# A change to a kernel

A Trainium2 kernel in raw Bass. Each change is traced through the code before it is run; then its result is given, and at the end why.

## The inputs

From the reference program:

~~~python
kernel_name = 'mk_vit_tower_cls_d1_tok_img1024_r4_9d7a92'
~~~

The reference program's inputs, by name, type and shape:

~~~text
x: float32 [64, 96, 96, 3]
cls_tok: float32 [1, 1, 256]
L0_tok_W_proj: float32 [256, 768]
L0_tok_b_proj: float32 [256]
L0_tok_pos_emb: float32 [36, 256]
L0_attn_W_qkv: float32 [256, 768]
L0_attn_b_qkv: float32 [768]
L0_attn_W_out: float32 [256, 256]
L0_attn_b_out: float32 [256]
L0_ffn_w1: float32 [1024, 256]
L0_ffn_conv_w: float32 [1024, 1, 3]
L0_ffn_conv_b: float32 [1024]
L0_ffn_w2: float32 [256, 1024]
~~~

## The kernel

This version passes the check below. Parts that the changes do not touch are left out, as marked.

~~~python
from contextlib import ExitStack
import numpy as np
import concourse.bass as bass
from concourse import mybir
F32 = mybir.dt.float32
BF16 = mybir.dt.bfloat16
ALU = mybir.AluOpType
ACT = mybir.ActivationFunctionType
AX = mybir.AxisListType
IMAGES, SIDE, CHANNELS = 64, 96, 3
PATCH = 16
GRID = SIDE // PATCH
TOKENS = GRID * GRID + 1
E = 256
HEADS = 16
DH = E // HEADS
HIDDEN = 1024
PATCH_DIM = PATCH * PATCH * CHANNELS
STRIP = PATCH * CHANNELS
LN_EPS = 1e-5
QUANT_EPS = 1e-5
QUANT_MAX = 127.0
ATTN_SCALE = E ** -0.5
ROUND = 12582912.0
P = 128
GI = 16
GROUPS = IMAGES // GI
GT = GI * TOKENS
HALF = GT // 2
HI = GI // 2
TILES = -(-GT // P)
ROWS = [min(P, GT - t * P) for t in range(TILES)]
BAND = GI * GRID
PC = PATCH_DIM // P
EC = E // P
HC = HIDDEN // P
PAIRS = GI // 2
SPAN = 64 + TOKENS
HH = HEADS // 2
TRI = 3
TK = TRI * TOKENS
NTRI = -(-HEADS // TRI)
DV = DH + 1
PITCH = TOKENS + 1
BANK = 512
XFILLS = 2 * PC
SIDE_POOL = (0, 2, 4, 6)
ROUND_ACT, ROUND_POOL = (1, 3, 5), (2, 4)
RING, HS_RING = 4, 3
QFILLS = 8
C_ID, C_ONE = 0, P
C_SUM = 2 * P
C_ALL = C_SUM + HEADS
def triple_start(j):
    return min(TRI * j, HEADS - TRI)
def slot(h):
    return h - triple_start(h // TRI)
def constants():
    c = np.zeros((P, C_ALL), np.float32)
    c[:, C_ID:C_ID + P] = np.eye(P)
    c[:, C_ONE:C_ONE + P] = 1.0
    for h in range(HEADS):
        c[slot(h) * TOKENS:(slot(h) + 1) * TOKENS, C_SUM + h] = 1.0
    return c
PER_GROUP = dict(
    x_left=8 * GRID, x_right=8 * GRID, xt_filled=XFILLS, xt_evac=XFILLS, patch_filled=TILES, h0_added=TILES,
    stats1=TILES, mv1=TILES, var1=TILES, rstd1=TILES, xn1=TILES, h0b=TILES, xnt_filled=TILES, xnt_evac=TILES,
    qk_filled=QFILLS, qk_evac=QFILLS, kb=16 * HH, v_filled=TILES, v_ready=TILES, v_stored=32, vblk=16 * HEADS,
    s_filled=PAIRS, mx=PAIRS, sub=PAIRS, probs=PAIRS, pt_filled=PAIRS, pt_evac=PAIRS,
    av_filled=PAIRS, rec=PAIRS, o_ready=PAIRS, ot_filled=PAIRS, ot_evac=PAIRS,
    op_filled=TILES, h1=TILES, stats2=TILES, mv2=TILES, var2=TILES, rstd2=TILES, xn2=TILES, am2=TILES,
    clip1=2, inv1=2, sc1=2, q1s=TILES, q1=TILES, q1t_filled=TILES, q1t_evac=TILES, dg1=TILES, rb_filled=TILES,
    rbc=1, g_filled=HC, hs=HC, acc0=HC, acc1=HC, side=len(SIDE_POOL), acc2_pool=len(SIDE_POOL), acc2=HC - len(SIDE_POOL), u=HC, mag=HC, amax=HC, amt_filled=1, am3=2, clip2=1, inv2=1,
    sc2=1, dg2=TILES, sb_filled=TILES, us=HC, q2=HC - len(ROUND_ACT) - len(ROUND_POOL), up_act=len(ROUND_ACT), q2_act=len(ROUND_ACT),
    up_pool=len(ROUND_POOL), q2_pool=len(ROUND_POOL), y_filled=TILES, out_ready=TILES, out_stored=16 * TILES,
)
CREDIT = dict(out_ready=1, out_stored=1)
def build(nc, x, cls_tok, w_proj, b_proj, pos, w_qkv, b_qkv, w_out, b_out, w1, conv_w, conv_b, w2, consts, out):
    ctx = ExitStack()
    with ctx:
        def sb(name, shape, dt=F32):
            return ctx.enter_context(nc.sbuf_tensor(name, shape, dt))
        def sem(name):
            return ctx.enter_context(nc.semaphore(name))
# ... lines 85 to 87 left out
        wpT = sb("wpT", [P, PC, E])
        wqkv = sb("wqkv", [P, EC, 3 * E])
        wout = sb("wout", [P, EC, E])
        t1 = sb("t1", [P, EC, HIDDEN], BF16)
        t2 = sb("t2", [P, HC, E], BF16)
        bqk = sb("bqk", [P, 4])
        bv = sb("bv", [P, E])
        bo = sb("bo", [P, E])
        cw = sb("cw", [P, HC, 3])
        cb = sb("cb", [P, HC])
        table = sb("table", [P, TILES, E])
        wstat = sb("wstat", [P, 12])
        xr = sb("xr", [BAND, GRID, PATCH_DIM])
        patT = sb("patT", [P, PC, GT])
        h0 = sb("h0", [P, TILES, E])
        st1 = sb("st1", [P, TILES, 6])
        mv1 = sb("mv1", [P, TILES, 2])
        small1 = sb("small1", [P, 3, TILES])
        xlnT = sb("xlnT", [P, EC, GT])
        qT = sb("qT", [P, EC, GT])
        kT = sb("kT", [P, EC, GT])
        kb = sb("kb", [P, EC, GI, HH, TOKENS])
        v = sb("v", [P, TILES, E])
        vblk = sb("vblk", [TK, GI, HEADS, DV])
        region = sb("region", [P, HC * GT])
        u = region[:, :].rearrange("p (c n) -> p c n", c=HC)
        probs = region[:, 0:3 * GT].rearrange("p (s h k) -> p s h k", s=3, h=HEADS)
        PTW = NTRI * SPAN
        pT = region[:, 3 * GT:3 * GT + 2 * PTW].rearrange("p (s j q) -> p s j q", s=2, j=NTRI)
        o_tok = region[:, 3 * GT + 2 * PTW:3 * GT + 2 * PTW + 2 * E].rearrange("p (s e) -> p s e", s=2)
        assert 3 * GT + 2 * PTW + 2 * E <= HC * GT
        mxb = sb("mxb", [P, 2, HEADS])
        recb = sb("recb", [P, 2, HEADS])
        oT = xlnT
        h1 = sb("h1", [P, TILES, E])
        st2 = sb("st2", [P, TILES, 6])
        mv2 = sb("mv2", [P, TILES, 2])
        small2 = sb("small2", [P, 7, TILES])
        xn2 = sb("xn2", [P, TILES, E])
        xn1 = xn2
        q1 = sb("q1", [P, 2, E], BF16)
        q1T = sb("q1T", [P, EC, GT], BF16)
        diag = sb("diag", [P, TILES, P])
        rbc = sb("rbc", [P, GT])
        hs = sb("hs", [P, HS_RING, GI * PITCH + 2])
        acc = sb("acc", [P, RING, GT])
        amax = sb("amax", [P, GT])
        small3 = sb("small3", [P, 4, TILES])
        q2 = sb("q2", [P, HC, GT], BF16)
        pt37 = xn2[0:TOKENS, 0:2, :]
        q2_flat = q2[:, :, :].rearrange("p c n -> p (c n)")
        wp_raw = q2_flat.bitcast(F32)[:, 0:2 * PATCH_DIM].rearrange("p (m k) -> p m k", m=2)
        w1_raw = region[:, 0:HC * E]
        w2_raw = region[:, HC * E:2 * HC * E]
        tern1 = q2_flat[:, 0:HC * E]
        tern2 = q2_flat[:, HC * E:2 * HC * E]
        ps = ctx.enter_context(nc.psum_tensor("ps", [P, 8 * BANK], F32))
        def bank(b, n=1):
            return ps[:, b * BANK:(b + n) * BANK]
        held = sem("held")
        vscr = nc.dram_tensor("vscr", [GT, E], F32).ap()
        tscr = nc.dram_tensor("tscr", [GT, E], F32).ap()
        S = {name: sem(name) for name in PER_GROUP}
        def upto(name, g, n=None):
            k = PER_GROUP[name]
            return g * k + (k if n is None else n) + CREDIT.get(name, 0)
        ld_cst, ld_wp, ld_w, ld_small, ld_tab, ld_w1, ld_w2 = (sem(n) for n in (
            "ld_cst", "ld_wp", "ld_w", "ld_small", "ld_tab", "ld_w1", "ld_w2"))
        tab_sum, tab_stored, tab_loaded, tab_zero = (sem(n) for n in ("tab_sum", "tab_stored", "tab_loaded", "tab_zero"))
        cleared, kb_cleared, wpt_filled, wpt_ready = (sem(n) for n in (
            "cleared", "kb_cleared", "wpt_filled", "wpt_ready"))
        w_abs, w_tot, w_mean, w_inv, w1_step, w2_step, tern, ternT_filled, ternT_ready = (sem(n) for n in (
            "w_abs", "w_tot", "w_mean", "w_inv", "w1_step", "w2_step", "tern", "ternT_filled", "ternT_ready"))
        identb_ready, vones, bv_scaled = sem("identb_ready"), sem("vones"), sem("bv_scaled")
        x_v = x.rearrange("(g b) (hp i) (wp j) c -> g wp (b hp) i (j c)", b=GI, i=PATCH, j=PATCH)
        out_v = out.rearrange("(g b) n e -> g (b n) e", b=GI)
        def pairs_of(t):
            return -(-(t * P + ROWS[t]) // (2 * TOKENS))
        def mid_order(with_front):
            order = []
            for s in range(PAIRS + 1):
                if s < PAIRS:
                    order.append(("scores", s))
                if s == 0:
                    order += [("qk_late", 6), ("qk_late", 7)]
                order += [("project", t) for t in range(2) if pairs_of(t) + 4 == s]
                if s >= 1:
                    order.append(("turn_probs", s - 1))
                if s < PAIRS:
                    order.append(("exp", s))
                order += [(k, s - d) for k, d in (("values", 2), ("turn_out", 3)) if s - d >= 0]
                if s == 0:
                    order += [("residual", t) for t in range(TILES)]
            order += [("pixels", 0), ("pixels", 1), ("values", 7), ("project", 2), ("norm2", 0), ("turn_out", 6),
                      ("pixels", 2), ("pixels", 3), ("pixels", 4), ("norm2", 1), ("project", 3), ("pixels", 5),
                      ("pixels", 6), ("turn_out", 7), ("norm2", 2), ("pixels", 7), ("pixels", 8), ("pixels", 9),
                      ("norm2", 3), ("project", 4), ("pixels", 10), ("pixels", 11)]
            return order if with_front else [(k, i) for k, i in order if k not in FRONT_STEPS]
        def back_order(with_front):
            first = range(TILES - 1)
            order = [("load_silu", 0), ("patch", 0), ("scale1", 0)] + [("diag1", t) for t in first]
            order += [("row_scale1", t) for t in first]
            order += [("quant1", 0), ("quant1", 1), ("norm2", 4), ("scale1", 1), ("diag1", 4), ("quant1", 2),
                      ("quant1", 3), ("row_scale1", 4), ("quant1", 4), ("rbc", 0), ("embed", 0), ("expand", 0),
                      ("expand", 1), ("patch", 1)]
            front = {0: [("norm1", 0), ("turn1", 0), ("embed", 1), ("patch", 2)],
                     1: [("norm1", 1), ("turn1", 1), ("embed", 2), ("patch", 3)],
                     2: [("norm1", 2), ("turn1", 2), ("embed", 3), ("patch", 4)],
                     3: [("norm1", 3), ("turn1", 3), ("embed", 4), ("qk", 0)],
                     4: [("norm1", 4), ("turn1", 4), ("qk", 1)],
                     5: [("qk", 2), ("qk", 3)],
                     6: [("vals", 0), ("vals", 1)],
                     7: [("keep_vals", 0), ("keep_vals", 1), ("vals", 2), ("vals", 3)],
                     8: [("keep_vals", 2), ("keep_vals", 3), ("vals", 4), ("qk", 4)],
                     9: [("keep_vals", 4), ("qk", 5)]}
            for c in range(HC + 3):
                if 2 <= c + 1 < HC:
                    order.append(("expand", c + 1))
                if c < HC:
                    order.append(("hidden", c))
                if 0 <= c - 1 < HC:
                    order.append(("conv", c - 1))
                order += front.get(c, [])
                order += [(k, c - d) for k, d in (("silu", 2), ("absmax", 3)) if 0 <= c - d < HC]
            order += [("turn_max", 0), ("scale2", 0)]
            order += [("diag2", t) for t in range(TILES)] + [("row_scale2", t) for t in range(TILES)]
            order += [("quant2", c) for c in range(HC)] + [("down", c) for c in range(HC)]
            order += [("result", t) for t in range(TILES)]
            return order if with_front else [(k, i) for k, i in order if k not in FRONT_STEPS]
        FRONT_STEPS = {"pixels", "patch", "embed", "norm1", "turn1", "qk", "vals", "keep_vals"}
        FRONT0 = [("pixels", i) for i in range(XFILLS)] + [
            ("patch", 0), ("patch", 1), ("embed", 0), ("patch", 2), ("embed", 1), ("norm1", 0), ("turn1", 0),
            ("patch", 3), ("embed", 2), ("norm1", 1), ("turn1", 1), ("patch", 4), ("embed", 3), ("norm1", 2),
            ("turn1", 2), ("embed", 4), ("norm1", 3), ("turn1", 3), ("qk", 0), ("norm1", 4), ("turn1", 4)]\
            + [("qk", i) for i in range(1, 4)] + [("w_sum", 0), ("w_sum", 1), ("w_scale", 0)]\
            + [(k, t) for t in range(TILES) for k in ("vals", "keep_vals")] + [("qk", 4), ("qk", 5), ("ternary", 0), ("ternary", 1)]\
            + [("turn_weights", 0)]
        def run(engine, steps):
            def play(order, g):
                for name, i in order:
                    if name in steps:
                        steps[name](g + 1 if name in FRONT_STEPS else g, i)
            play(FRONT0, -1)
            with engine.Fori(0, GROUPS - 1) as g:
                play(mid_order(True) + back_order(True), g)
            play(mid_order(False) + back_order(False), GROUPS - 1)
        QK = [(n, m) for m0 in (2, 0) for n in range(2) for m in (m0, m0 + 1)]
        def taps(c, k):
            return hs[:, c % HS_RING, k:k + GI * PITCH].rearrange("p (b n) -> p b n", b=GI)[:, :, 0:TOKENS]
        def wait_conv(engine, g, c):
            if c in SIDE_POOL:
                engine.wait_ge(S["acc2_pool"], upto("acc2_pool", g, SIDE_POOL.index(c) + 1))
            else:
                engine.wait_ge(S["acc2"], upto("acc2", g, sum(k not in SIDE_POOL for k in range(c + 1))))
        def hidden_bank(c):
            return 2 * ((c + 1) % 2)
        def project_at(t):
            return bank([7, 7, 2, 3, 7][t])[:, 0:E]
        def qk_bank(i):
            return bank(5 if i in (1, 3, 7) else 4)
        def down_at(t):
            return bank([6, 7, 5][t // 2])[:, (t % 2) * E:(t % 2 + 1) * E]
        block = ctx.enter_context(nc.Block())
        @block.sync
        def _(sp):
            def load_x(g):
                for wp in range(GRID):
                    sp.dma_start(xr[:, wp, :].rearrange("p (i k) -> p i k", i=PATCH), x_v[g, wp])\
                        .then_inc(S["x_left" if wp < GRID // 2 else "x_right"], 16)
            sp.dma_start(wp_raw, w_proj.rearrange("(m p) k -> p m k", p=P)).then_inc(ld_wp, 16)
            load_x(0)
            sp.wait_ge(tab_sum, 1)
            sp.dma_start(tscr.rearrange("(b n) e -> n b e", n=TOKENS),
                         pt37[:, 0:1, :].to_broadcast([TOKENS, GI, E])).then_inc(tab_stored, 16)
            sp.wait_ge(tab_stored, 16)
            full = (TILES - 1) * P
            sp.dma_start(table[:, 0:TILES - 1, :], tscr[0:full].rearrange("(t p) e -> p t e", p=P))\
                .then_inc(tab_loaded, 16)
            sp.dma_start(table[0:ROWS[-1], TILES - 1, :], tscr[full:GT]).then_inc(tab_loaded, 16)
            sp.dma_start(w1_raw.rearrange("p (c k) -> p c k", c=HC), w1.rearrange("(c p) k -> p c k", p=P))\
                .then_inc(ld_w1, 16)
            sp.dma_start(wqkv[:, :, :], w_qkv.rearrange("(m p) n -> p m n", p=P)).then_inc(ld_w, 16)
            sp.dma_start(wout[:, :, :], w_out.rearrange("(m p) n -> p m n", p=P)).then_inc(ld_w, 16)
            sp.dma_start(w2_raw.rearrange("p (m k) -> p m k", m=EC), w2.rearrange("(m p) k -> p m k", p=P))\
                .then_inc(ld_w2, 16)
            def keys(g, first):
                if not first:
                    sp.wait_ge(S["s_filled"], upto("s_filled", g, 0))
                    sp.sem_inc(held, 1)
                sp.wait_ge(S["qk_evac"], upto("qk_evac", g, 4))
                for h in range(HH):
                    rows = slice(h * DH, (h + 1) * DH)
                    sp.dma_start(kb[rows, :, :, h, :].rearrange("p m b k -> p (m b) k"),
                                 kT[rows, :, :].rearrange("p m (b k) -> p (m b) k", b=GI)).then_inc(S["kb"], 16)
            def values(g, first):
                sp.wait_ge(S["v_ready"], upto("v_ready", g))
                full = (TILES - 1) * P
                sp.dma_start(vscr[0:full].rearrange("(t p) e -> p t e", p=P), v[:, 0:TILES - 1, :])\
                    .then_inc(S["v_stored"], 16)
                sp.dma_start(vscr[full:GT], v[0:ROWS[-1], TILES - 1, :]).then_inc(S["v_stored"], 16)
                if not first:
                    sp.wait_ge(S["av_filled"], upto("av_filled", g, 0))
                    sp.sem_inc(held, 1)
                sp.wait_ge(S["v_stored"], upto("v_stored", g))
                for h in range(HEADS):
                    sp.dma_start(vblk[slot(h) * TOKENS:(slot(h) + 1) * TOKENS, :, h, 0:DH],
                                 vscr[:, h * DH:(h + 1) * DH].rearrange("(b k) d -> k b d", k=TOKENS))\
                        .then_inc(S["vblk"], 16)
            def outputs(g):
                for t in range(TILES):
                    sp.wait_ge(S["out_ready"], upto("out_ready", g, t + 1))
                    sp.dma_start(out_v[g, t * P:t * P + ROWS[t]], h1[0:ROWS[t], t, :])\
                        .then_inc(S["out_stored"], 16)
            sp.wait_ge(kb_cleared, 2)
            keys(0, True)
            values(0, True)
            with sp.Fori(0, GROUPS - 1) as g:
                sp.wait_ge(S["xt_filled"], upto("xt_filled", g))
                sp.sem_inc(held, 1)
                load_x(g + 1)
                keys(g + 1, False)
                values(g + 1, False)
                outputs(g)
            outputs(GROUPS - 1)
            sp.wait_ge(S["out_stored"], upto("out_stored", GROUPS - 1))
        @block.gpsimd
        def _(pool):
            for dst in (mv1[:, :, :], mv2[:, :, :], small2[:, :, :], small3[:, :, :]):
                pool.memset(dst, 1.0).then_inc(cleared, 1)
            pool.memset(patT[:, :, :], 0.0).then_inc(cleared, 1)
            pool.memset(small1[:, 2, :], -0.5).then_inc(cleared, 1)
            pool.memset(hs[:, :, :], 0.0).then_inc(cleared, 1)
            pool.memset(vblk[:, :, :, :], 0.0).then_inc(kb_cleared, 1)
            pool.memset(kb[:, :, :, :, :], 0.0).then_inc(kb_cleared, 1)
            pool.wait_ge(cleared, 7)
            pool.wait_ge(ld_cst, 16)
            pool.wait_ge(kb_cleared, 2)
            pool.tensor_scalar(vblk[:, :, :, DH],
                               cst[0:TK, C_SUM:C_ALL].unsqueeze(1).to_broadcast([TK, GI, HEADS]),
                               1.0, 0.0, ALU.mult, ALU.add).then_inc(vones, 1)
            def rstd1(g, t):
                pool.wait_ge(S["mv1"], upto("mv1", g, t + 1))
                pool.sem_inc(held, 1)
                pool.tensor_scalar(small1[:, 0, t:t + 1], mv1[:, t, 1:2], LN_EPS, 0.0, ALU.add, ALU.add).then_inc(S["var1"], 1)
                pool.wait_ge(S["var1"], upto("var1", g, t + 1))
                pool.tensor_tensor(small1[:, 1, t:t + 1], small1[:, 0, t:t + 1], small1[:, 2, t:t + 1], ALU.pow)\
                    .then_inc(S["rstd1"], 1)
            def residual(g, t):
                r = ROWS[t]
                pool.wait_ge(S["xn1"], upto("xn1", g, t + 1))
                pool.tensor_tensor(h0[0:r, t, :], h0[0:r, t, :], bo[0:r, :], ALU.add).then_inc(S["h0b"], 1)
            def rstd2(g, t):
                pool.wait_ge(S["mv2"], upto("mv2", g, t + 1))
                pool.sem_inc(held, 1)
                pool.tensor_scalar(small2[:, 0, t:t + 1], mv2[:, t, 1:2], LN_EPS, 0.0, ALU.add, ALU.add).then_inc(S["var2"], 1)
                pool.wait_ge(S["var2"], upto("var2", g, t + 1))
                pool.tensor_tensor(small2[:, 1, t:t + 1], small2[:, 0, t:t + 1], small1[:, 2, t:t + 1], ALU.pow)\
                    .then_inc(S["rstd2"], 1)
            def conv(g, c):
                if c in SIDE_POOL:
                    n = SIDE_POOL.index(c) + 1
                    a = acc[:, c % RING].rearrange("p (b n) -> p b n", b=GI)
                    pool.wait_ge(S["acc1"], upto("acc1", g, c + 1))
                    pool.sem_inc(held, 1)
                    pool.tensor_scalar(taps(c, 2), taps(c, 2), cw[:, c, 2:3], 1.0, ALU.mult, ALU.mult)\
                        .then_inc(S["side"], 1)
                    pool.wait_ge(S["side"], upto("side", g, n))
                    pool.tensor_tensor(a, taps(c, 2), a, ALU.add).then_inc(S["acc2_pool"], 1)
            def quant2(g, c):
                if c in ROUND_POOL:
                    n = ROUND_POOL.index(c) + 1
                    pool.wait_ge(S["us"], upto("us", g, c + 1))
                    pool.sem_inc(held, 1)
                    pool.tensor_scalar(u[:, c], u[:, c], 1.0, ROUND, ALU.mult, ALU.add).then_inc(S["up_pool"], 1)
                    pool.wait_ge(S["up_pool"], upto("up_pool", g, n))
                    pool.sem_inc(held, 1)
                    pool.tensor_scalar(q2[:, c], u[:, c], 1.0, -ROUND, ALU.mult, ALU.add)\
                        .then_inc(S["q2_pool"], 1)
            pool.wait_ge(ld_small, 16 * 6)
            run(pool, dict(conv=conv, quant2=quant2, embed=rstd1, residual=residual, project=rstd2))
        @block.scalar
        def _(act):
# ... lines 370 to 387 left out
            def pixels(g, f):
                w, c = divmod(f, PC)
                act.wait_ge(S["xt_filled"], upto("xt_filled", g, f + 1))
                dst = patT[:, c, :].rearrange("p (b n) -> p b n", b=GI)[:, :, 1:TOKENS]\
                    .rearrange("p b (h w) -> p w b h", w=GRID)
                act.activation(dst[:, 3 * w:3 * w + 3],
                               bank(4 + f % 2)[:, 0:3 * BAND].rearrange("p (w b h) -> p w b h", w=3, b=GI),
                               ACT.Copy).then_inc(S["xt_evac"], 1)
            def turn1(g, t):
                act.wait_ge(S["xnt_filled"], upto("xnt_filled", g, t + 1))
                r = ROWS[t]
                act.activation(xlnT[:, :, t * P:t * P + r],
                               bank(4 + t % 2)[:, 0:2 * P].rearrange("p (m q) -> p m q", m=2)[:, :, 0:r], ACT.Copy)\
                    .then_inc(S["xnt_evac"], 1)
            def qk(g, i):
                n, m = QK[i]
                act.wait_ge(S["qk_filled"], upto("qk_filled", g, i + 1))
                dst = qT if m < 2 else kT
                act.activation(dst[:, m % 2, n * HALF:(n + 1) * HALF], qk_bank(i)[:, 0:HALF], ACT.Identity,
                               bias=bqk[:, m:m + 1]).then_inc(S["qk_evac"], 1)
            def exp(g, p):
                act.wait_ge(S["sub"], upto("sub", g, p + 1))
                act.activation(probs[0:SPAN, p % 3], probs[0:SPAN, p % 3], ACT.Exp).then_inc(S["probs"], 1)
            def turn_probs(g, p):
                act.wait_ge(S["pt_filled"], upto("pt_filled", g, p + 1))
                if p >= 2:
                    act.wait_ge(S["av_filled"], upto("av_filled", g, p - 1))
                act.activation(pT[0:TK, p % 2].rearrange("p (a j) q -> p a j q", a=2),
                               bank(4, 2)[0:TK].rearrange("p (a c) -> p a c", a=2)[:, :, 0:3 * SPAN]
                               .rearrange("p a (j q) -> p a j q", j=3), ACT.Copy).then_inc(S["pt_evac"], 1)
            def turn_out(g, p):
                act.wait_ge(S["ot_filled"], upto("ot_filled", g, p + 1))
                for i in range(2):
                    col = (2 * p + i) * TOKENS
                    ins = act.activation(oT[:, :, col:col + TOKENS],
                                         bank(7)[:, 0:2 * P].rearrange("p (m q) -> p m q", m=2)
                                         [:, :, 64 * i:64 * i + TOKENS], ACT.Copy)
                ins.then_inc(S["ot_evac"], 1)
            def quant1(g, t):
                r = ROWS[t]
                if t in (0, TILES - 1):
                    act.wait_ge(S["sc1"], upto("sc1", g, 1 + t // (TILES - 1)))
                act.activation(xn2[0:r, t, :], xn2[0:r, t, :], ACT.Copy, scale=small2[0:r, 4, t:t + 1], bias=ROUND)\
                    .then_inc(S["q1s"], 1)
                if 1 <= t < TILES - 1:
                    turn_quant(g, t - 1)
                if t >= TILES - 2:
                    turn_quant(g, t)
            def turn_quant(g, t):
                r = ROWS[t]
                act.wait_ge(S["q1t_filled"], upto("q1t_filled", g, t + 1))
                act.activation(q1T[:, :, t * P:t * P + r],
                               bank(2 + t % 2)[:, 0:P].bitcast(BF16).rearrange("p (m q) -> p m q", m=2)[:, :, 0:r],
                               ACT.Copy).then_inc(S["q1t_evac"], 1)
            def rbc_copy(g, _):
                act.wait_ge(S["rb_filled"], upto("rb_filled", g))
                act.activation(rbc[:, :], bank(0, 2)[:, 0:GT], ACT.Copy).then_inc(S["rbc"], 1)
            def hidden(g, c):
                act.wait_ge(S["hs"], upto("hs", g, c + 1))
                if c >= RING:
                    act.wait_ge(S["amax"], upto("amax", g, c - RING + 1))
                act.activation(acc[:, c % RING].rearrange("p (b n) -> p b n", b=GI), taps(c, 1), ACT.Identity,
                               bias=cb[:, c:c + 1], scale=cw[:, c, 1:2]).then_inc(S["acc0"], 1)
            def silu(g, c):
                wait_conv(act, g, c)
                act.activation(u[:, c], acc[:, c % RING], ACT.Silu).then_inc(S["u"], 1)
                act.wait_ge(S["u"], upto("u", g, c + 1))
                act.activation(acc[:, c % RING], u[:, c], ACT.Abs).then_inc(S["mag"], 1)
            def quant2(g, c):
                if c in ROUND_ACT:
                    n = ROUND_ACT.index(c) + 1
                    act.wait_ge(S["us"], upto("us", g, c + 1))
                    act.activation(u[:, c], u[:, c], ACT.Copy, bias=ROUND).then_inc(S["up_act"], 1)
                    act.wait_ge(S["up_act"], upto("up_act", g, n))
                    act.activation(q2[:, c], u[:, c], ACT.Copy, bias=-ROUND).then_inc(S["q2_act"], 1)
            def load_silu(g, _):
                act.activation(wstat[:, 8:9], ident[:, 0:1], ACT.Silu)
            run(act, dict(pixels=pixels, turn1=turn1, qk=qk, qk_late=qk, exp=exp, turn_probs=turn_probs,
                          turn_out=turn_out, load_silu=load_silu, quant1=quant1, rbc=rbc_copy, hidden=hidden,
                          silu=silu, quant2=quant2))
        @block.tensor
        def _(pe):
            def transpose(dst, src):
                n = src.shape[0]
                idt = ident if src.dtype == F32 else identb
                return pe.transpose(dst, src, idt[0:n, 0:n])
            pe.wait_ge(ld_cst, 16)
            pe.wait_ge(ld_wp, 16)
            for k in range(3):
                for a in range(2):
                    for m in range(EC):
                        c = 2 * k + a
                        ins = transpose(bank(k)[:, a * E + m * P:a * E + (m + 1) * P],
                                        wp_raw[:, m, c * P:(c + 1) * P])
                ins.then_inc(wpt_filled, 1)
            def pixels(g, f):
                w, c = divmod(f, PC)
                if c == 0:
                    half = "x_right" if w else "x_left"
                    pe.wait_ge(S[half], upto(half, g))
                if f < 2 and not (isinstance(g, int) and g == 0):
                    pe.wait_ge(S["pt_evac"], upto("pt_evac", g, 0))
                if f >= 2:
                    pe.wait_ge(S["xt_evac"], upto("xt_evac", g, f - 1))
                for k in range(3):
                    ins = transpose(bank(4 + f % 2)[:, k * BAND:(k + 1) * BAND],
                                    xr[:, 3 * w + k, c * P:(c + 1) * P])
                ins.then_inc(S["xt_filled"], 1)
            def patch(g, t):
                if t == 0:
                    pe.wait_ge(wpt_ready, 3)
                    pe.wait_ge(S["xt_evac"], upto("xt_evac", g))
                if t == 1 and not (isinstance(g, int) and g == 0):
                    pe.wait_ge(S["h1"], upto("h1", g, 0))
                if t >= 2:
                    pe.wait_ge(S["h0_added"], upto("h0_added", g, t - 1))
                r = ROWS[t]
                for c in range(PC):
                    ins = pe.matmul(bank(6 + t % 2)[0:r, 0:E], patT[:, c, t * P:t * P + r], wpT[:, c, :],
                                    start=(c == 0), stop=(c == PC - 1))
                ins.then_inc(S["patch_filled"], 1)
            def turn1(g, t):
                r = ROWS[t]
                pe.wait_ge(S["xn1"], upto("xn1", g, t + 1))
                if t >= 2:
                    pe.wait_ge(S["xnt_evac"], upto("xnt_evac", g, t - 1))
                if t == TILES - 1:
                    pe.wait_ge(S["qk_evac"], upto("qk_evac", g, 1))
                for m in range(EC):
                    ins = transpose(bank(4 + t % 2)[:, m * P:m * P + r], xn1[0:r, t, m * P:(m + 1) * P])
                ins.then_inc(S["xnt_filled"], 1)
            def qk(g, i):
                n, m = QK[i]
                if i == 0:
                    if isinstance(g, int) and g == 0:
                        pe.wait_ge(ld_w, 32)
                    pe.wait_ge(S["xnt_evac"], upto("xnt_evac", g, -(-HALF // P)))
                if i == 1:
                    pe.wait_ge(S["xnt_evac"], upto("xnt_evac", g))
                if i >= 2:
                    pe.wait_ge(S["qk_evac"], upto("qk_evac", g, {5: 5, 6: 6}.get(i, i - 1)))
                if i == 7:
                    pe.wait_ge(S["out_ready"], upto("out_ready", g, 0))
                for k in range(EC):
                    ins = pe.matmul(qk_bank(i)[:, 0:HALF], wqkv[:, k, m * P:(m + 1) * P],
                                    xlnT[:, k, n * HALF:(n + 1) * HALF], start=(k == 0), stop=(k == EC - 1))
                ins.then_inc(S["qk_filled"], 1)
            def vals(g, t):
                r = ROWS[t]
                if t == 0:
                    pe.wait_ge(S["h0_added"], upto("h0_added", g))
                if t >= 2:
                    pe.wait_ge(S["v_ready"], upto("v_ready", g, t - 1))
                for k in range(EC):
                    ins = pe.matmul(bank(6 + t % 2)[0:r, 0:E], xlnT[:, k, t * P:t * P + r], wqkv[:, k, 2 * E:3 * E],
                                    start=(k == 0), stop=(k == EC - 1))
                ins.then_inc(S["v_filled"], 1)
            def sbank(p):
                return 2 * ((p + 1) % 2)
            def scores(g, p):
                if p == 0:
                    pe.wait_ge(S["qk_evac"], upto("qk_evac", g, 6))
                    pe.wait_ge(S["kb"], upto("kb", g))
                if p == PAIRS // 2:
                    pe.wait_ge(S["qk_evac"], upto("qk_evac", g))
                if p >= 2:
                    pe.wait_ge(S["sub"], upto("sub", g, p - 1))
                for m in range(EC):
                    for i in range(2):
                        img = 2 * p + i
                        w = 64 if i == 0 else TOKENS
                        ins = pe.matmul(bank(sbank(p) + m)[64 * i:64 * i + w, 0:HALF],
                                        qT[:, m, img * TOKENS:img * TOKENS + w],
                                        kb[:, m, img].rearrange("p h k -> p (h k)"), start=True, stop=True)
                ins.then_inc(S["s_filled"], 1)
            def turn_probs(g, p):
                pe.wait_ge(S["probs"], upto("probs", g, p + 1))
                if p == 0:
                    pe.wait_ge(S["qk_evac"], upto("qk_evac", g))
                    pe.wait_ge(S["out_ready"], upto("out_ready", g, 0))
                if p >= 1:
                    pe.wait_ge(S["pt_evac"], upto("pt_evac", g, p))
                flat = probs[:, p % 3].rearrange("p h k -> p (h k)")
                for j in range(NTRI):
                    a = triple_start(j) * TOKENS
                    ins = transpose(bank(4 + j // 3)[0:TK, (j % 3) * SPAN:(j % 3 + 1) * SPAN], flat[0:SPAN, a:a + TK])
                ins.then_inc(S["pt_filled"], 1)
            def values(g, p):
                pe.wait_ge(S["pt_evac"], upto("pt_evac", g, p + 1))
                if p == 0:
                    pe.wait_ge(vones, 1)
                    pe.wait_ge(S["vblk"], upto("vblk", g))
                    pe.wait_ge(S["v_ready"], upto("v_ready", g))
                if p >= 1:
                    pe.wait_ge(S["o_ready"], upto("o_ready", g, p))
                for j in range(NTRI):
                    h, n = TRI * j, min(TRI, HEADS - TRI * j)
                    for i in range(2):
                        w = 64 if i == 0 else TOKENS
                        ins = pe.matmul(bank(6)[64 * i:64 * i + w, h * DV:(h + n) * DV],
                                        pT[0:TK, p % 2, j, 64 * i:64 * i + w],
                                        vblk[:, 2 * p + i, h:h + n, :].rearrange("p h d -> p (h d)"),
                                        start=True, stop=True)
                ins.then_inc(S["av_filled"], 1)
            def turn_out(g, p):
                pe.wait_ge(S["o_ready"], upto("o_ready", g, p + 1))
                if p >= 1:
                    pe.wait_ge(S["ot_evac"], upto("ot_evac", g, p))
                for t in range(2):
                    if p == pairs_of(t) + 1:
                        pe.wait_ge(S["h1"], upto("h1", g, t + 1))
                for m in range(EC):
                    ins = transpose(bank(7)[:, m * P:m * P + SPAN], o_tok[0:SPAN, p % 2, m * P:(m + 1) * P])
                ins.then_inc(S["ot_filled"], 1)
            def project(g, t):
                r = ROWS[t]
                pe.wait_ge(S["ot_evac"], upto("ot_evac", g, pairs_of(t) + (t < 2)))
                if t == 2:
                    pe.wait_ge(S["sub"], upto("sub", g))
                for k in range(EC):
                    ins = pe.matmul(project_at(t)[0:r], oT[:, k, t * P:t * P + r], wout[:, k, :],
                                    start=(k == 0), stop=(k == EC - 1))
                ins.then_inc(S["op_filled"], 1)
            def quant1(g, t):
                r = ROWS[t]
                pe.wait_ge(S["q1"], upto("q1", g, t + 1))
                if t >= 2:
                    pe.wait_ge(S["q1t_evac"], upto("q1t_evac", g, t - 1))
                view = bank(2 + t % 2)[:, 0:P].bitcast(BF16)
                for m in range(EC):
                    ins = transpose(view[:, m * P:m * P + r], q1[0:r, t % 2, m * P:(m + 1) * P])
                ins.then_inc(S["q1t_filled"], 1)
            def row_scale(g, t, b, ready, filled):
                r = ROWS[t]
                pe.wait_ge(S[ready], upto(ready, g, t + 1))
                pe.matmul(bank(b, 2)[:, t * P:t * P + r], ones[0:r, :], diag[0:r, t, 0:r],
                          start=True, stop=True).then_inc(S[filled], 1)
            def row_scale1(g, t):
                row_scale(g, t, 0, "dg1", "rb_filled")
            def expand(g, c):
                if c == 0:
                    pe.wait_ge(S["q1t_evac"], upto("q1t_evac", g))
                if c == 1:
                    pe.wait_ge(S["rbc"], upto("rbc", g))
                if c >= 2:
                    pe.wait_ge(S["hs"], upto("hs", g, c - 1))
                for n in range(2):
                    for k in range(EC):
                        ins = pe.matmul(bank(hidden_bank(c) + n)[:, 0:HALF], t1[:, k, c * P:(c + 1) * P],
                                        q1T[:, k, n * HALF:(n + 1) * HALF], start=(k == 0), stop=(k == EC - 1))
                ins.then_inc(S["g_filled"], 1)
            def turn_max(g, _):
                pe.wait_ge(S["amax"], upto("amax", g))
                for t in range(TILES):
                    ins = transpose(bank(0, 2)[0:ROWS[t], t * P:(t + 1) * P], amax[:, t * P:t * P + ROWS[t]])
                ins.then_inc(S["amt_filled"], 1)
            def row_scale2(g, t):
                row_scale(g, t, 2, "dg2", "sb_filled")
            def down(g, c):
                if c in ROUND_ACT:
                    pe.wait_ge(S["q2_act"], upto("q2_act", g, ROUND_ACT.index(c) + 1))
                elif c in ROUND_POOL:
                    pe.wait_ge(S["q2_pool"], upto("q2_pool", g, ROUND_POOL.index(c) + 1))
                else:
                    pe.wait_ge(S["q2"], upto("q2", g, sum(k not in ROUND_ACT + ROUND_POOL for k in range(c + 1))))
                for t in range(TILES):
                    r = ROWS[t]
                    ins = pe.matmul(down_at(t)[0:r], q2[:, c, t * P:t * P + r], t2[:, c, :],
                                    start=(c == 0 and t % 2 == 0), stop=(c == HC - 1), skip_group_check=True)
                    if c == HC - 1:
                        ins.then_inc(S["y_filled"], 1)
            def w_scale(g, _):
                pe.wait_ge(w_abs, 2)
                pe.matmul(bank(3)[:, 0:2], ones, wstat[:, 0:2], start=True, stop=True).then_inc(w_tot, 1)
            def turn_weights(g, _):
                pe.wait_ge(tern, 2)
                pe.wait_ge(identb_ready, 1)
                for m in range(EC):
                    for c in range(HC):
                        ins = transpose(bank(1 + m).bitcast(BF16)[:, c * P:(c + 1) * P],
                                        tern1[:, c * E + m * P:c * E + (m + 1) * P])
                    ins.then_inc(ternT_filled, 1)
                for half in range(2):
                    for c in range(HC // 2):
                        for m in range(EC):
                            ins = transpose(bank([3, 0][half]).bitcast(BF16)[:, (2 * c + m) * P:(2 * c + m + 1) * P],
                                            tern2[:, m * HIDDEN + (half * 4 + c) * P:m * HIDDEN + (half * 4 + c + 1) * P])
                    ins.then_inc(ternT_filled, 1)
                pe.wait_ge(ternT_ready, 4)
            run(pe, dict(pixels=pixels, patch=patch, qk=qk, qk_late=qk, vals=vals, scores=scores,
                         turn_probs=turn_probs, values=values, turn_out=turn_out, project=project, quant1=quant1,
                         turn1=turn1, row_scale1=row_scale1, expand=expand, turn_max=turn_max,
                         row_scale2=row_scale2, down=down, w_scale=w_scale, turn_weights=turn_weights))
        @block.vector
        def _(dve):
# ... lines 683 to 692 left out
            dve.tensor_scalar(bv[:, :], bv[:, :], ATTN_SCALE, None, ALU.mult).then_inc(bv_scaled, 1)
            def embed(g, t):
                r = ROWS[t]
                if isinstance(g, int) and g == 0 and t == 0:
# ... lines 697 to 704 left out
                dve.bn_aggr(mv1[0:r, t, :], st1[0:r, t, :]).then_inc(S["mv1"], 1)
            def norm1(g, t):
                r = ROWS[t]
                dve.wait_ge(S["rstd1"], upto("rstd1", g, t + 1))
                dve.tensor_scalar(xn1[0:r, t, :], h0[0:r, t, :], mv1[0:r, t, 0:1], small1[0:r, 1, t:t + 1],
                                  ALU.subtract, ALU.mult).then_inc(S["xn1"], 1)
            def keep_vals(g, t):
                r = ROWS[t]
                if t == 0 and not (isinstance(g, int) and g == 0):
                    dve.wait_ge(S["v_stored"], upto("v_stored", g, 0))
                if t == 0:
                    dve.wait_ge(bv_scaled, 1)
                dve.wait_ge(S["v_filled"], upto("v_filled", g, t + 1))
                dve.scalar_tensor_tensor(out=v[0:r, t, :], in0=bank(6 + t % 2)[0:r, 0:E], scalar=ATTN_SCALE,
                                         in1=bv[0:r, :], op0=ALU.mult, op1=ALU.add)\
                    .then_inc(S["v_ready"], 1)
            def sview(p):
                return bank(2 * ((p + 1) % 2), 2)[0:SPAN].rearrange("p (m c) -> p m c", m=2)[:, :, 0:HALF]\
                    .rearrange("p m (h k) -> p m h k", h=HH)
            def scores(g, p):
                dve.wait_ge(S["s_filled"], upto("s_filled", g, p + 1))
                mx = mxb[0:SPAN, p % 2, :].rearrange("p (m h) -> p m h", m=2)
                dve.tensor_reduce(mx, sview(p), AX.X, ALU.max).then_inc(S["mx"], 1)
                dve.wait_ge(S["mx"], upto("mx", g, p + 1))
                if p >= 3:
                    dve.wait_ge(S["pt_filled"], upto("pt_filled", g, p - 2))
                dst = probs[0:SPAN, p % 3].rearrange("p (m h) k -> p m h k", m=2)
                dve.tensor_tensor(dst, sview(p), mx.unsqueeze(3).to_broadcast([SPAN, 2, HH, TOKENS]),
                                  ALU.subtract).then_inc(S["sub"], 1)
            def values(g, p):
                dve.wait_ge(S["av_filled"], upto("av_filled", g, p + 1))
                av = bank(6)[0:SPAN, 0:HEADS * DV].rearrange("p (h d) -> p h d", d=DV)
                dve.reciprocal(recb[0:SPAN, p % 2, :], av[:, :, DH]).then_inc(S["rec"], 1)
                dve.wait_ge(S["rec"], upto("rec", g, p + 1))
                if p >= 2:
                    dve.wait_ge(S["ot_filled"], upto("ot_filled", g, p - 1))
                dve.tensor_tensor(o_tok[0:SPAN, p % 2].rearrange("p (h d) -> p h d", d=DH), av[:, :, 0:DH],
                                  recb[0:SPAN, p % 2, :].unsqueeze(2).to_broadcast([SPAN, HEADS, DH]), ALU.mult)\
                    .then_inc(S["o_ready"], 1)
# ... lines 744 to 756 left out
            def norm2(g, t):
                r = ROWS[t]
                dve.wait_ge(S["rstd2"], upto("rstd2", g, t + 1))
                dve.tensor_scalar(xn2[0:r, t, :], h1[0:r, t, :], mv2[0:r, t, 0:1], small2[0:r, 1, t:t + 1],
                                  ALU.subtract, ALU.mult).then_inc(S["xn2"], 1)
                dve.wait_ge(S["xn2"], upto("xn2", g, t + 1))
                dve.tensor_reduce(small2[0:r, 2, t:t + 1], xn2[0:r, t, :], AX.X, ALU.max,
                                  apply_absolute_value=True).then_inc(S["am2"], 1)
            def scale1(g, part):
                ts = slice(0, TILES - 1) if part == 0 else slice(TILES - 1, TILES)
                top, clip, sc, back, inv = (small2[:, k, ts] for k in range(2, 7))
                dve.wait_ge(S["am2"], upto("am2", g, ts.stop))
                dve.tensor_scalar(clip, top, QUANT_EPS, None, ALU.max).then_inc(S["clip1"], 1)
                dve.wait_ge(S["clip1"], upto("clip1", g, part + 1))
                dve.reciprocal(inv, clip).then_inc(S["inv1"], 1)
                dve.tensor_scalar(back, clip, 1.0 / QUANT_MAX, wstat[:, 4:5], ALU.mult, ALU.mult)
                dve.wait_ge(S["inv1"], upto("inv1", g, part + 1))
                dve.tensor_scalar(sc, inv, QUANT_MAX, None, ALU.mult).then_inc(S["sc1"], 1)
            def diagonal(t, scale, done):
                r = ROWS[t]
                dve.tensor_scalar(diag[0:r, t, 0:r], ident[0:r, 0:r], scale[0:r, t:t + 1], None, ALU.mult)\
                    .then_inc(S[done], 1)
            def diag1(g, t):
                if t in (0, TILES - 1):
                    dve.wait_ge(S["sc1"], upto("sc1", g, 1 + t // (TILES - 1)))
                diagonal(t, small2[:, 5, :], "dg1")
            def diag2(g, t):
                if t == 0:
                    dve.wait_ge(S["sc2"], upto("sc2", g))
                diagonal(t, small3[:, 2, :], "dg2")
            def quant1(g, t):
                r = ROWS[t]
                dve.wait_ge(S["q1s"], upto("q1s", g, t + 1))
                if t >= 2:
                    dve.wait_ge(S["q1t_filled"], upto("q1t_filled", g, t - 1))
                dve.tensor_scalar(q1[0:r, t % 2, :], xn2[0:r, t, :], ROUND, None, ALU.subtract)\
                    .then_inc(S["q1"], 1)
            def hidden(g, c):
                if c == 0:
                    dve.wait_ge(S["rbc"], upto("rbc", g))
                dve.wait_ge(S["g_filled"], upto("g_filled", g, c + 1))
                if c >= HS_RING:
                    wait_conv(dve, g, c - HS_RING)
                src = bank(hidden_bank(c), 2).rearrange("p (n c) -> p n c", n=2)[:, :, 0:HALF]\
                    .rearrange("p n (b k) -> p n b k", b=HI)
                dst = taps(c, 1).rearrange("p (n b) k -> p n b k", n=2)
                dve.tensor_tensor(dst, src, rbc[:, :].rearrange("p (n b k) -> p n b k", n=2, b=HI), ALU.mult)\
                    .then_inc(S["hs"], 1)
            def conv(g, c):
                a = acc[:, c % RING].rearrange("p (b n) -> p b n", b=GI)
                dve.wait_ge(S["acc0"], upto("acc0", g, c + 1))
                dve.scalar_tensor_tensor(out=a, in0=taps(c, 0), scalar=cw[:, c, 0:1], in1=a,
                                         op0=ALU.mult, op1=ALU.add).then_inc(S["acc1"], 1)
                if c not in SIDE_POOL:
                    dve.wait_ge(S["acc1"], upto("acc1", g, c + 1))
                    dve.scalar_tensor_tensor(out=a, in0=taps(c, 2), scalar=cw[:, c, 2:3], in1=a,
                                             op0=ALU.mult, op1=ALU.add).then_inc(S["acc2"], 1)
            def absmax(g, c):
                dve.wait_ge(S["mag"], upto("mag", g, c + 1))
                if c >= 1:
                    dve.wait_ge(S["amax"], upto("amax", g, c))
                dve.tensor_tensor(amax[:, :], acc[:, c % RING], amax[:, :] if c else acc[:, c % RING], ALU.max)\
                    .then_inc(S["amax"], 1)
            def scale2(g, _):
                last = TILES - 1
                dve.wait_ge(S["amt_filled"], upto("amt_filled", g))
# ... lines 823 to 836 left out
            def quant2(g, c):
                if c == 0:
                    dve.wait_ge(S["sb_filled"], upto("sb_filled", g))
                dve.tensor_tensor(u[:, c], u[:, c], bank(2, 2)[:, 0:GT], ALU.mult).then_inc(S["us"], 1)
                for k in ([c - 1] if c else []) + ([c] if c == HC - 1 else []):
                    if k not in ROUND_ACT + ROUND_POOL:
                        dve.wait_ge(S["us"], upto("us", g, k + 1))
                        dve.tensor_scalar(q2[:, k], u[:, k], ROUND, ROUND, ALU.add, ALU.subtract)\
                            .then_inc(S["q2"], 1)
            def result(g, t):
                r = ROWS[t]
                if t % 2 == 0:
                    dve.wait_ge(S["y_filled"], upto("y_filled", g, min(t + 2, TILES)))
                dve.scalar_tensor_tensor(out=h1[0:r, t, :], in0=down_at(t)[0:r], scalar=small3[0:r, 3, t:t + 1],
                                         in1=h1[0:r, t, :], op0=ALU.mult, op1=ALU.add).then_inc(S["out_ready"], 1)
            def w_sum(g, k):
                dve.wait_ge((ld_w1, ld_w2)[k], 16)
                dve.tensor_reduce(wstat[:, k:k + 1], (w1_raw, w2_raw)[k], AX.X, ALU.add,
                                  apply_absolute_value=True).then_inc(w_abs, 1)
            def w_scale(g, _):
                dve.wait_ge(w_tot, 1)
                dve.tensor_scalar(wstat[:, 4:6], bank(3)[:, 0:2], 1.0 / (HIDDEN * E), QUANT_EPS,
                                  ALU.mult, ALU.max).then_inc(w_mean, 1)
                dve.wait_ge(w_mean, 1)
                dve.reciprocal(wstat[:, 6:8], wstat[:, 4:6]).then_inc(w_inv, 1)
            def ternary(g, k):
                raw, done = ((w1_raw, tern1), (w2_raw, tern2))[k]
                step = (w1_step, w2_step)[k]
                dve.wait_ge(w_inv, 1)
                dve.tensor_scalar(raw, raw, wstat[:, 6 + k:7 + k], ROUND, ALU.mult, ALU.add).then_inc(step, 1)
                dve.wait_ge(step, 1)
                dve.tensor_scalar(raw, raw, ROUND, 1.0, ALU.subtract, ALU.min).then_inc(step, 1)
                dve.wait_ge(step, 2)
                dve.wait_ge(wpt_filled, 3)
                dve.tensor_scalar(done, raw, -1.0, None, ALU.max).then_inc(tern, 1)
            def turn_weights(g, _):
                for m in range(EC):
                    dve.wait_ge(ternT_filled, m + 1)
                    dve.tensor_copy(t1[:, m, :], bank(1 + m).bitcast(BF16)).then_inc(ternT_ready, 1)
                for half in range(2):
                    dve.wait_ge(ternT_filled, 3 + half)
                    dve.tensor_copy(t2[:, 4 * half:4 * half + 4, :].rearrange("p c e -> p (c e)"),
                                    bank([3, 0][half]).bitcast(BF16)).then_inc(ternT_ready, 1)
            run(dve, dict(embed=embed, norm1=norm1, keep_vals=keep_vals, scores=scores, values=values, project=project,
                          norm2=norm2, scale1=scale1, diag1=diag1, quant1=quant1, hidden=hidden, conv=conv,
                          absmax=absmax, scale2=scale2, diag2=diag2, quant2=quant2, result=result,
                          w_sum=w_sum, w_scale=w_scale, ternary=ternary, turn_weights=turn_weights))
_INS = ['x', 'cls_tok', 'L0_tok_W_proj', 'L0_tok_b_proj', 'L0_tok_pos_emb', 'L0_attn_W_qkv', 'L0_attn_b_qkv',
        'L0_attn_W_out', 'L0_attn_b_out', 'L0_ffn_w1', 'L0_ffn_conv_w', 'L0_ffn_conv_b', 'L0_ffn_w2']
def kernel(**inputs):
# ... lines 887 to 891 left out
    for name, a in given:
        arrays[f"in_{name}_dram"] = a
        args.append(nc.dram_tensor(f"in_{name}_dram", a.shape, mybir.dt.from_np(a.dtype), kind="ExternalInput").ap())
    args.append(nc.dram_tensor("out_0_dram", (IMAGES, TOKENS, E), F32, kind="ExternalOutput").ap())
# ... lines 896 to 899 left out
~~~

## The check

Each version is built for the chip and then run in the instruction-level simulator with its race detector on. The run must end, and the outputs must be finite and agree with the reference within bounds. A version can fail by a data race, a semaphore race, a deadlock, NaN or inf, wrong values, a read of memory that it has not written, or a refusal by the build. The simulator fills memory that was never written with NaN and refuses most reads of bytes that still belong to an earlier tile.

## Change 1, to the kernel above

~~~diff
--- before.py
+++ after.py
@@ -190,16 +190,16 @@
             order += [("quant1", 0), ("quant1", 1), ("norm2", 4), ("scale1", 1), ("diag1", 4), ("quant1", 2),
                       ("quant1", 3), ("row_scale1", 4), ("quant1", 4), ("rbc", 0), ("embed", 0), ("expand", 0),
                       ("expand", 1), ("patch", 1)]
-            front = {0: [("norm1", 0), ("turn1", 0), ("embed", 1), ("patch", 2)],
-                     1: [("norm1", 1), ("turn1", 1), ("embed", 2), ("patch", 3)],
-                     2: [("norm1", 2), ("turn1", 2), ("embed", 3), ("patch", 4)],
-                     3: [("norm1", 3), ("turn1", 3), ("embed", 4), ("qk", 0)],
-                     4: [("norm1", 4), ("turn1", 4), ("qk", 1)],
-                     5: [("qk", 2), ("qk", 3)],
-                     6: [("vals", 0), ("vals", 1)],
-                     7: [("keep_vals", 0), ("keep_vals", 1), ("vals", 2), ("vals", 3)],
-                     8: [("keep_vals", 2), ("keep_vals", 3), ("vals", 4), ("qk", 4)],
-                     9: [("keep_vals", 4), ("qk", 5)]}
+            front = {0: [("norm1", 0), ("turn1", 0)],
+                     1: [("embed", 1), ("patch", 2)],
+                     2: [("norm1", 1), ("turn1", 1), ("embed", 2), ("patch", 3)],
+                     3: [("norm1", 2), ("turn1", 2), ("embed", 3), ("patch", 4)],
+                     4: [("norm1", 3), ("turn1", 3), ("embed", 4), ("qk", 0)],
+                     5: [("qk", 1), ("norm1", 4), ("turn1", 4)],
+                     6: [("qk", 2), ("vals", 0)],
+                     7: [("keep_vals", 0), ("qk", 3), ("vals", 1)],
+                     8: [("vals", 2), ("keep_vals", 1)],
+                     9: [("vals", 3), ("vals", 4)], 10: [("qk", 4)]}
             for c in range(HC + 3):
                 if 2 <= c + 1 < HC:
                     order.append(("expand", c + 1))
@@ -207,10 +207,10 @@
                     order.append(("hidden", c))
                 if 0 <= c - 1 < HC:
                     order.append(("conv", c - 1))
-                order += front.get(c, [])
-                order += [(k, c - d) for k, d in (("silu", 2), ("absmax", 3)) if 0 <= c - d < HC]
-            order += [("turn_max", 0), ("scale2", 0)]
-            order += [("diag2", t) for t in range(TILES)] + [("row_scale2", t) for t in range(TILES)]
+                late = [(k, c - d) for k, d in (("silu", 2), ("absmax", 3)) if 0 <= c - d < HC]
+                order += front.get(c, []) + late if c < HC else late + front.get(c, [])
+            order += [("turn_max", 0), ("scale2", 0), ("qk", 5)]
+            order += [("diag2", t) for t in range(TILES)] + [("keep_vals", t) for t in range(2, TILES)] + [("row_scale2", t) for t in range(TILES)]
             order += [("quant2", c) for c in range(HC)] + [("down", c) for c in range(HC)]
             order += [("result", t) for t in range(TILES)]
             return order if with_front else [(k, i) for k, i in order if k not in FRONT_STEPS]
@@ -218,8 +218,8 @@
         FRONT0 = [("pixels", i) for i in range(XFILLS)] + [
             ("patch", 0), ("patch", 1), ("embed", 0), ("patch", 2), ("embed", 1), ("norm1", 0), ("turn1", 0),
             ("patch", 3), ("embed", 2), ("norm1", 1), ("turn1", 1), ("patch", 4), ("embed", 3), ("norm1", 2),
-            ("turn1", 2), ("embed", 4), ("norm1", 3), ("turn1", 3), ("qk", 0), ("norm1", 4), ("turn1", 4)]\
-            + [("qk", i) for i in range(1, 4)] + [("w_sum", 0), ("w_sum", 1), ("w_scale", 0)]\
+            ("turn1", 2), ("embed", 4), ("norm1", 3), ("turn1", 3), ("qk", 0), ("qk", 1), ("norm1", 4),
+            ("turn1", 4), ("qk", 2), ("qk", 3)] + [("w_sum", 0), ("w_sum", 1), ("w_scale", 0)]\
             + [(k, t) for t in range(TILES) for k in ("vals", "keep_vals")] + [("qk", 4), ("qk", 5), ("ternary", 0), ("ternary", 1)]\
             + [("turn_weights", 0)]
         def run(engine, steps):
@@ -523,6 +523,8 @@
                         pe.wait_ge(ld_w, 32)
                     pe.wait_ge(S["xnt_evac"], upto("xnt_evac", g, -(-HALF // P)))
                 if i == 1:
+                    pe.wait_ge(S["xnt_evac"], upto("xnt_evac", g, TILES - 1))
+                if i == 2:
                     pe.wait_ge(S["xnt_evac"], upto("xnt_evac", g))
                 if i >= 2:
                     pe.wait_ge(S["qk_evac"], upto("qk_evac", g, {5: 5, 6: 6}.get(i, i - 1)))
~~~

### Trace

1. Inventory of the diff, in order.
 - `front` in `back_order`: moves norm1, turn1, embed, patch, qk, vals and keep_vals to other trips. It touches, among others, PSUM banks 4 to 7, xn1, xlnT, qT, kT, v, and the semaphores xnt_*, qk_*, v_filled, v_ready, h0_added.
 - The loop tail: silu/absmax (`late`) go before the front steps when c >= HC.
 - After the loop: `("qk", 5)` follows scale2, and `keep_vals` 2 to 4 sit between diag2 and row_scale2.
 - `FRONT0`: qk 1 goes before norm1 4 / turn1 4.
 - PE `qk`: i == 1 waits xnt_evac for 4, i == 2 waits for all 5.

2. Sizes. TOKENS = 37, GT = 592, HALF = 296, TILES = 5, ROWS = 128 ×4 and 80. HC = 1024 // 128 = 8, so `range(HC + 3)` gives c = 0..10 and the keys 9 and 10 of `front` are both played. QK is (0,2), (0,3), (1,2), (1,3), (0,0), (0,1), (1,0), (1,1).

3. Does qk 1 read xlnT columns not yet written? It has n = 0, columns 0 to 295, covered by tiles 0 to 2; the new wait `upto("xnt_evac", g, TILES - 1)` is for 4 tiles. Its output is bank 5, last used by turn1 3 (4 + 3 % 2 = 5), whose evacuation is the fourth xnt_evac. Both needs are met.

4. qk 2 has n = 1, columns 296 to 591, and bank 4. The moved wait for all five xnt_evac covers both the data and turn1 4, which uses bank 4. turn1 4 itself waits `qk_evac` for 1, so qk 0 has left bank 4 first. qk 3 in bank 5 waits qk_evac 2, after qk 1's evacuation. Nothing is open here.

5. Does turn1 4 behind qk 1 block PE and ACT on each other? In trip c = 5 PE plays qk 1, turn1 4; ACT plays qk 1's evacuation, then turn1 4's. qk 1 needs xnt_evac 4, which ACT made at c = 4 through turn1 3. turn1 4 needs xn1 5, which DVE makes in norm1 4 of c = 5, after pool's rstd1 4 from embed's slot at c = 4. No cycle. The same order in `FRONT0` gives the same result.

6. Patch and embed. Patch 2 at c = 1 needs h0_added 1 (embed 0, before the loop). Patch 3 at c = 2 needs 2 (embed 1, c = 1). Patch 4 at c = 3 needs 3 (embed 2, c = 2). Embed 2, 3, 4 follow their patch by one trip. Some lines of embed are left out, but its place in the order leaves each producer ahead of its consumer.

7. The vals steps on PE carry these waits:
 `if t == 0: pe.wait_ge(S["h0_added"], upto("h0_added", g))`
 `if t >= 2: pe.wait_ge(S["v_ready"], upto("v_ready", g, t - 1))`
 The only increment of v_ready is in DVE's keep_vals, one per tile. By hand, for the first Fori trip, g = 0, front group 1. FRONT0 plays all five vals/keep_vals pairs for group 0, so v_ready stands at 5.
 - c = 6: vals 0, after qk 2's wait on every xnt_evac; h0_added is complete from embed 4 at c = 4.
 - c = 7: DVE keep_vals 0 brings v_ready to 6; PE vals 1.
 - c = 8: PE vals 2 needs 5 + 1 = 6, present. DVE keep_vals 1 brings v_ready to 7.
 - c = 9: PE vals 3 needs 5 + 2 = 7, present.
 - c = 9: PE vals 4 needs 5 + 3 = 8.

8. Who supplies the eighth v_ready? It is keep_vals 2. In the new order that step comes from `[("keep_vals", t) for t in range(2, TILES)]`, after turn_max, scale2 and the five diag2 steps. On DVE the queue after keep_vals 1 is: absmax 5 at the end of c = 8, absmax 6 at c = 9, absmax 7 at c = 10, scale2, diag2 0 to 4, keep_vals 2.

9. Can DVE reach keep_vals 2 while PE stands in vals 4? scale2 opens, in a printed line, with `dve.wait_ge(S["amt_filled"], upto("amt_filled", g))`, for g = 0 a value of 1. amt_filled has no CREDIT, and its only increment is `ins.then_inc(S["amt_filled"], 1)` in PE's turn_max. On PE turn_max stands after vals 3, vals 4 (c = 9) and qk 4 (c = 10). Each engine's instruction stream is its own, and a wait in it holds what follows: the Trainium skill's SBUF-independent account of the architecture says each engine has its own program counter and the engines meet only through semaphores. So PE waits for v_ready 8, which DVE gives behind scale2, and DVE waits for amt_filled 1, which PE gives behind vals 4.

10. Could another path break the ring? The left-out lines of scale2 come after its first wait, so they cannot let DVE past it. The lines left out of the DVE block near keep_vals lie inside embed and project or before the steps; none sits between keep_vals 1 and scale2 in that queue. v_ready is not in CREDIT (only out_ready and out_stored are). ACT and pool only increment other names; SP merely waits on v_ready in `values`. The ring is closed by counts, whatever the timing.

11. Is a fault met sooner? Up to c = 8, bank 6 for vals 0 follows patch 4 through h0_added 5, and bank 7 for vals 1 follows patch 3 through the same wait. vals 2 in bank 6 follows keep_vals 0 by v_ready 6, and vals 3 in bank 7 follows keep_vals 1 by v_ready 7. kT is rewritten by qk 0 to 3 after the earlier group's kb transfers, which scores already waited for through `upto("kb", g)`. hidden and expand use banks 0 to 3 only. The reuse of v by keep_vals 0 still waits v_stored. No unordered access appears before the stop. The swap of `late` for c >= HC only brings absmax forward. Moving keep_vals 2 to 4 near the end, before down uses banks 6 and 7, is never reached.

12. Weighing. The qk and turn1 edits hold. The certain fault on every schedule is vals 4 at c = 9 needing v_ready 8 of 7 while keep_vals 2 is queued behind scale2, whose amt_filled comes from a PE step queued behind vals 4. The expectation is a deadlock in the first Fori trip, with no earlier failure visible in the printed lines.

Verdict before the run: it deadlocks (chance of passing: 2 in 100).

### Result

The version deadlocked.

~~~text
DeadlockException: Deadlock detected!
simulate(): machine quiescent with 26 timeline(s) still parked — deadlock:
  core 0 I-161: parked on SemWait { wait: SyncWait { sync_type: semaphore, id: 119, ant_name: Some("v_ready"), wait_mode: sem_ge_reg, wait_value: None, wait_reg: Some("SP_tmp_158") }, receive_overhead_ns: 0 }
  core 0 I-1780: parked on SemWait { wait: SyncWait { sync_type: semaphore, id: 119, ant_name: Some("v_ready"), wait_mode: sem_ge_reg, wait_value: None, wait_reg: Some("PE_tmp_1710") }, receive_overhead_ns: 29 }
  core 0 I-2740: parked on SemWait { wait: SyncWait { sync_type: semaphore, id: 161, ant_name: Some("amt_filled"), wait_mode: sem_ge_reg, wait_value: None, wait_reg: Some("DVE_tmp_2595") }, receive_overhead_ns: 7 }
[cut]
~~~

## Trying a fix

Steps 7 to 9 found this: I-1780 is PE's `vals` 4 on `v_ready`, I-2740 is DVE's `scale2` on `amt_filled`. I-161 is SP's `values`, a bystander; the rest is cut. `keep_vals` 2 has to precede `scale2`; holding back only that step keeps most of the reordering.

~~~diff
--- before.py
+++ after.py
@@ -200,5 +200,5 @@
                      7: [("keep_vals", 0), ("qk", 3), ("vals", 1)],
                      8: [("vals", 2), ("keep_vals", 1)],
-                     9: [("vals", 3), ("vals", 4)], 10: [("qk", 4)]}
+                     9: [("vals", 3), ("keep_vals", 2), ("vals", 4)], 10: [("qk", 4)]}
             for c in range(HC + 3):
                 if 2 <= c + 1 < HC:
@@ -211,5 +211,5 @@
                 order += front.get(c, []) + late if c < HC else late + front.get(c, [])
             order += [("turn_max", 0), ("scale2", 0), ("qk", 5)]
-            order += [("diag2", t) for t in range(TILES)] + [("keep_vals", t) for t in range(2, TILES)] + [("row_scale2", t) for t in range(TILES)]
+            order += [("diag2", t) for t in range(TILES)] + [("keep_vals", t) for t in range(3, TILES)] + [("row_scale2", t) for t in range(TILES)]
             order += [("quant2", c) for c in range(HC)] + [("down", c) for c in range(HC)]
             order += [("result", t) for t in range(TILES)]
~~~

At c = 9 DVE now plays `keep_vals` 2 on `vals` 2 of c = 8, so `v_ready` reaches 8 and PE passes `vals` 4 to `turn_max`. Each tile is still kept once, and `keep_vals` 3 and 4 need only fills already issued. They still read banks 7 and 6 before `quant2` feeds `down`. The remaining risk is a hidden race in the late steps, but banks 4 and 5 stay guarded by `qk_evac`, so a pass is likely. Chance of passing: 90 in 100.

The patched version passed the check.

The run shows that with `("keep_vals", 2)` ahead of vals 4 the check finds no deadlock and no race; the patched version was not run on a chip. The patch cures the ring and gives up the late place of keep_vals 2 alone. The text before the patch overstates "has to precede": with `("vals", 4)` behind turn_max instead, keep_vals 2 could follow `scale2`. The two hunks, one move, were not tested apart.

## Why change 1 failed

A wait opens only if its increment is not queued behind something that needs a step queued behind this same wait, directly or through other engines. Before the change, `("keep_vals", 2)` stood at trip 8, ahead of both vals 4 and `scale2`, and needed only a fill already queued. A chip would hang too, since the Trainium skill's page on debugging hangs names unsatisfiable semaphore waits as a cause; not run.

The trace in hindsight. The trace's forecast was right, by the right cause. Steps 7 to 9 decided it.

Step 8 is false in one place: it puts after keep_vals 1 "absmax 5 at the end of c = 8". For c = 8, not below HC = 8, the line gives `late + front.get(c, [])`, so absmax 5 comes before keep_vals 1; after it stand absmax 6, absmax 7, scale2 and diag2. The ring is unaffected.

Step 6 rested partly on the left-out lines of embed. The pass of the patched version bears out that the moves of patch, embed, norm1, turn1 and qk hid no second fault that the check finds.

To carry over. When steps are moved in an order list shared by several engines, check for each increment that a moved step makes or waits for, and for each moved wait that stands ahead of an increment, that no wait ahead of the increment on its own engine needs, directly or through other engines, a step queued behind the wait for that increment.
